# A change to a kernel

A Trainium2 kernel in raw Bass. Each change is traced through the code before it is run; then its result is given, and at the end why.

## The inputs

The reference program's inputs, by name, type and shape:

~~~text
x: float32 [2500, 256]
src: int32 [42500]
dst: int32 [42500]
edge_attr_256: float32 [42500, 256]
edge_attr_64: float32 [42500, 64]
edge_type_8: int32 [42500]
L0_gnn_W1: float32 [8, 256, 256]
L0_gnn_self_w1: float32 [256, 256]
L0_gnn_b1: float32 [256]
L0_gnn_W2: float32 [8, 256, 256]
L0_gnn_self_w2: float32 [256, 256]
L0_gnn_b2: float32 [256]
L1_gnn_W_edge: float32 [64, 64]
L1_gnn_W_n2m: float32 [128, 256]
L1_gnn_Wq: float32 [128, 128]
L1_gnn_bq: float32 [128]
L1_gnn_Wk: float32 [128, 128]
L1_gnn_bk: float32 [128]
L1_gnn_Wv: float32 [128, 128]
L1_gnn_bv: float32 [128]
L1_gnn_We: float32 [128, 64]
L1_gnn_Wskip: float32 [128, 128]
L1_gnn_bskip: float32 [128]
L1_gnn_Wbeta: float32 [1, 384]
L1_gnn_W_m2n: float32 [256, 128]
L2_gnn_W_l1: float32 [256, 256]
L2_gnn_b1: float32 [256]
L2_gnn_W_r1: float32 [256, 256]
L2_gnn_W_l2: float32 [256, 256]
L2_gnn_b2: float32 [256]
L2_gnn_W_r2: float32 [256, 256]
L3_gnn_W1: float32 [256, 256]
L3_gnn_b1: float32 [256]
L3_gnn_W2: float32 [256, 256]
L3_gnn_b2: float32 [256]
~~~

## The kernel

This version passes the check below. Parts that the changes do not touch are left out, as marked.

~~~python
import concourse.bass as bass
from concourse import mybir
from contextlib import ExitStack
F32 = mybir.dt.float32
BF16 = mybir.dt.bfloat16
I32 = mybir.dt.int32
ALU = mybir.AluOpType
ACT = mybir.ActivationFunctionType
AX = mybir.AxisListType
P = 128
N = 2500
E = 42500
D = 256
REL = 8
DM = 128
DR = 64
HEADS = 4
HC = DM // HEADS
NB = -(-N // P)
LAST = N - (NB - 1) * P
NPAD = NB * P
TILES = -(-E // P)
EP = TILES * P
COLS = TILES
CH = 3
TQ = TILES // CH
SLOTS = TILES + NB - 1
# ... lines 28 to 37 stand in the diff
WC = D + 1
SM_SCALE = float(HC) ** -0.5
BIASES = ["l0_b1", "l0_b2", "l1_qs", "l1_kv", "l2_b1", "l2_b2", "l3_b1", "l3_b2"]
EPS = 1e-5
SLOPE = 0.015
class At:
    def __init__(self, i, step, k):
        self.i, self.step, self.k = i, step, k
# ... lines 46 to 48 left out
    def of(self, ring):
        return self.k % ring
    @property
    def turn(self):
        return self.k // self.step if self.i is None else self.i + self.k // self.step
    def in_ring(self, ring):
        return self.k // ring if self.i is None else self.i * (self.step // ring) + self.k // ring
    def plus(self, d):
        return At(self.i, self.step, self.k + d)
def dyn(at):
    return bass.ds(at.n, 1)
def pipeline(eng, count, step, stages, beside=()):
    first, last = max(lead for lead, _ in stages), min(lead for lead, _ in stages)
# ... lines 62 to 65 left out
    for tick in range(-first, -last):
        for lead, body in stages:
# ... lines 68 to 76 left out
    for tick in range(turns * step - last, count - last):
        for lead, body in stages:
            if 0 <= tick + lead < count:
                body(At(None, step, tick + lead))
class Chain:
    def __init__(self, eng, sem):
        self.eng, self.sem, self.count, self.loop = eng, sem, 0, None
# ... lines 84 to 89 left out
    def step(self, ins):
        ins.then_inc(self.sem, 1)
        self.count += 1
    def link(self, ins):
        self.step(ins)
        self.after()
# ... lines 96 to 102 left out
def build(nc, a, out):
    top = ExitStack()
    def sb(name, shape, dt=F32, ctx=top):
        return ctx.enter_context(nc.sbuf_tensor(name, shape, dt))
    def sem(name):
        return top.enter_context(nc.semaphore(name))
    def dram(name, shape):
        return nc.dram_tensor(name, shape, F32, kind="Internal").ap()
    x = sb("x", [P, NB, D])
    h = sb("h", [P, NB, D])
    s = sb("s", [P, NB, D])
# ... lines 114 to 121 stand in the diff
    ones = sb("ones", [P, P])
    iota_s = sb("iota_s", [P, SLOTS])
    iota_t = sb("iota_t", [P, CH])
# ... lines 125 to 131 stand in the diff
    identb = sb("identb", [P, P], BF16)
    iota = sb("iota", [P, P])
    biases = sb("biases", [P, len(BIASES), D])
    small = sb("small", [P, 4, NB])
    ps = top.enter_context(nc.psum_tensor("ps", [P, 8, 512], F32))
    records = nc.dram_tensor("records", (EP, 4), I32, kind="Internal").ap()
    edge_sorted = dram("edge_sorted", (EP, DR + D))
    table0 = dram("table0", (NPAD * REL, D))
    table1 = dram("table1", (NPAD * REL, D))
    kv_table = dram("kv_table", (NPAD, 2 * DM))
    h_table = dram("h_table", (NPAD, D))
    h1_table = dram("h1_table", (NPAD, D))
# ... lines 144 to 153 stand in the diff
        with ExitStack() as ctx:
            first_next = sb("first_next", [P, 4], I32, ctx)
            block_of = sb("block_of", [P, COLS + 1], I32, ctx)
            block_f = sb("block_f", [P, COLS + 1], F32, ctx)
            breaks = sb("breaks", [P, COLS], F32, ctx)
            count = sb("count", [P, 1], F32, ctx)
            loaded, filled, iotas, x_cleared, x_loaded = (
                sem(f"in_{n}") for n in ("loaded", "filled", "iotas", "x_cleared", "x_loaded"))
            counted, total = sem("breaks_counted"), sem("breaks_total")
            with nc.Block() as block:
                @block.sync
                def _(sp):
                    sp.dma_start(rec_p[:, :, :].rearrange("p t c -> p (t c)"),
                                 a["records"][0:EP, :].rearrange("(p t) c -> p (t c)", p=P)).then_inc(loaded, 16)
                    sp.dma_start(first_next[:, :], a["records"][COLS:EP + 1:COLS, :]).then_inc(loaded, 16)
                    sp.wait_ge(x_cleared, 1)
                    sp.dma_start(x[:, 0:NB - 1, :], a["x"][0:(NB - 1) * P, :].rearrange("(b p) f -> p b f", p=P)).then_inc(x_loaded, 16)
                    sp.dma_start(x[0:LAST, NB - 1, :], a["x"][(NB - 1) * P:N, :]).then_inc(x_loaded, 16)
                    sp.dma_start(biases[:, :, :].rearrange("p k c -> p (k c)"), a["biases"].to_broadcast([P, len(BIASES) * D])).then_inc(x_loaded, 16)
                    load_weights(sp, w_rel, a["l0_w1"])
                    sp.wait_ge(x_loaded, 48)
                @block.gpsimd
                def _(pool):
                    pool.memset(x[:, NB - 1, :], 0.0).then_inc(x_cleared, 1)
                    pool.memset(ones[:, :], 1.0).then_inc(filled, 1)
                    pool.memset(ident[:, :], 1.0).then_inc(filled, 1)
                    pool.wait_ge(filled, 2)
                    pool.affine_select(out=ident[:, :], in_=ident[:, :], pattern=[[1, P]], compare_op=ALU.is_equal,
                                       fill=0.0, base=0, channel_multiplier=-1).then_inc(filled, 1)
                    pool.iota(iota[:, :], [[1, P]], 0, 0, allow_small_or_imprecise_dtypes=True).then_inc(iotas, 1)
                    pool.iota(iota_s[:, :], [[1, SLOTS]], 0, 0, allow_small_or_imprecise_dtypes=True).then_inc(iotas, 1)
                    pool.iota(iota_t[:, :], [[TQ, CH]], 0, 1, allow_small_or_imprecise_dtypes=True).then_inc(iotas, 1)
                @block.tensor
                def _(pe):
                    pe.wait_ge(filled, 3)
                    pe.wait_ge(counted, 1)
                    pe.matmul(ps[:, 0, 0:1], ones[:, :], count[:, :], start=True, stop=True).then_inc(total, 1)
                @block.vector
                def _(v):
# ... lines 193 to 199 stand in the diff
                    c.link(v.tensor_copy(block_f[:, :], block_of[:, :]))
                    c.link(v.tensor_tensor(breaks[:, :], block_f[:, 0:COLS], block_f[:, 1:], ALU.is_gt))
                    v.tensor_reduce(count[:, :], breaks[:, :], AX.X, ALU.add).then_inc(counted, 1)
                    v.wait_ge(total, 1)
                    c.step(v.tensor_scalar(unsorted[:, :], ps[0:1, 0, 0:1], 1.0, None, ALU.min))
    def sort_edges():
        RB = next(k for k in (3, 2, 1) if COLS % k == 0)
        BUCKETS = NB + 1
        with ExitStack() as ctx:
            block_of = sb("block_of2", [P, COLS], I32, ctx)
            block_f = sb("block_f2", [P, COLS], F32, ctx)
            hit, run, tmp, place, every = (sb(n, [P, COLS], F32, ctx) for n in ("hit", "run", "tmp", "place", "every"))
# ... lines 212 to 214 left out
            base = sb("base", [P, BUCKETS], F32, ctx)
            attr = sb("attr", [P, RB, DR + D], F32, ctx)
            rec = sb("rec", [P, RB, 4], I32, ctx)
            copied, tri_ready, totals_ready, prefix_ready, places_ready, rec_staged, tick = (
                sem(f"sort_{n}") for n in ("copied", "tri", "totals", "prefix", "places", "staged", "tick"))
# ... lines 220 to 225 left out
            with nc.Block() as block:
                @block.sync
                def _(sp):
# ... lines 229 to 233 left out
                    with sp.If(flag > 0):
                        columns = a["edge_attrs"].rearrange("(p t) f -> p t f", p=P)
# ... lines 236 to 275 left out
                def _(pe):
                    flag = is_unsorted(pe)
                    with pe.If(flag > 0):
                        pe.wait_ge(tri_ready, 1)
                        pe.wait_ge(totals_ready, 1)
                        pe.matmul(ps[:, 0, 0:BUCKETS], tri[:, :], tot[:, :], start=True, stop=True).then_inc(prefix_ready, 1)
                        pe.matmul(ps[:, 1, 0:BUCKETS], ones[:, :], tot[:, :], start=True, stop=True).then_inc(prefix_ready, 1)
                @block.vector
                def _(v):
                    flag = is_unsorted(v)
                    with v.If(flag > 0):
# ... lines 287 to 310 left out
                        v.tensor_copy(tmp[:, 0:1], place[:, 0:1]).then_inc(places_ready, 1)
    def make_slots():
        with ExitStack() as ctx:
            rt = sb("rt", [TQ, CH, P, 4], I32, ctx)
            first = sb("first", [TQ, CH], I32, ctx)
            start = sb("start", [TQ, CH], F32, ctx)
            fields = sb("fields", [TQ, 3, CH, P], F32, ctx)
            typ = sb("typ", [TQ, CH, P], F32, ctx)
            begun = sb("begun", [TQ, CH, SLOTS], F32, ctx)
# ... lines 320 to 327 stand in the diff
                    sp.dma_start(rt[:, :, :, :].rearrange("q c p f -> q c (p f)"),
                                 records.rearrange("(c q p) f -> q c (p f)", c=CH, q=TQ)).then_inc(loaded, 16)
                @block.tensor
                def _(pe):
                    pe.wait_ge(begun_ready, 1)
# ... lines 333 to 340 stand in the diff
                @block.vector
                def _(v):
                    c = chain
                    v.wait_ge(loaded, 16)
                    c.link(v.tensor_scalar(first[:, :], rt[:, :, 0, 0], LOG_P, None, ALU.logical_shift_right))
                    c.link(v.tensor_copy(start[:, :], first[:, :]))
                    c.link(v.tensor_scalar(start[:, :], start[:, :], float(NB - 1), None, ALU.min))
                    c.link(v.tensor_tensor(start[:, :], start[:, :], iota_t[0:TQ, :], ALU.add))
                    c.link(v.memset(start[0:1, 0:1], 1e9))
                    for k in range(CH):
                        ins = v.tensor_scalar(begun[:, k, :], iota_s[0:TQ, :], start[:, k:k + 1], None, ALU.is_ge)
                        c.step(ins) if k < CH - 1 else ins.then_inc(begun_ready, 1)
# ... lines 353 to 361 stand in the diff
                        ins = v.tensor_scalar(pick[:, k, :], tile[0:TQ, :], iota_t[0:TQ, k:k + 1], None, ALU.is_equal)
                        c.step(ins) if k < CH - 1 else ins.then_inc(pick_ready, 1)
# ... lines 364 to 375 stand in the diff
    stats = sb("stats", [P, NB, 6])
    x_measured, measured_tiles = sem("x_measured"), [0]
    normed, norm_tiles = sem("normed"), [0]
    def normalised(act, dest, b):
        return act.activation(dest, x[:, b, :].rearrange("p o c -> p (o c)"), ACT.Relu, bias=small[:, 3, b], scale=small[:, 2, b])
    def layernorm(name, write=True, measured=False, meanwhile=None, outputs=None):
        with ExitStack() as ctx:
# ... lines 383 to 385 left out
            with nc.Block() as block:
# ... lines 387 to 405 left out
                def _(act):
                    act.wait_ge(var_ready, nth)
                    act.activation(small[:, 1, :], small[:, 0, :], ACT.Sqrt).then_inc(std_ready, 1)
                    if write:
                        act.wait_ge(scale_ready, nth)
                        for b in range(NB):
                            act.activation(h[:, b, :], x[:, b, :], ACT.Relu, bias=small[:, 3, b:b + 1],
                                           scale=small[:, 2, b:b + 1]).then_inc(normed, 1)
                        norm_tiles[0] += NB
                if outputs is not None:
# ... lines 416 to 438 stand in the diff
    def onehot_maker(v, base):
# ... lines 440 to 465 stand in the diff
            act.wait_ge(added, base + t.plus(BANKS + 1).n)
            act.wait_ge(collected, base + t.plus(4).n)
            act.copy(into[:, block, 0:width], now[:, t.of(4):t.of(4) + 1, 0:width]).then_inc(collected, 1)
        return collect
    def clear_sums(v, base, into, width, cleared, count=2):
        if base == 0:
            v.sem_inc(added, BANKS)
            v.sem_inc(collected, 4)
        v.memset(now[:, 3, 0:width], 0.0).then_inc(cleared, 1)
        v.memset(into[:, :, 0:width], 0.0).then_inc(cleared, 1)
        v.wait_ge(cleared, count)
    tin_ready, turned_in, tin_turned = sem("tin_ready"), sem("tin_turned"), sem("turned_copied")
    multiplied = [sem(f"multiplied{k}") for k in range(5)]
# ... lines 479 to 485 left out
    def node_products(ctx, products):
        if not products:
            return (lambda sp: None), (), ()
        each, tiles, base = len(products), calls["tile"], calls[0]
# ... lines 490 to 495 left out
        work = {"pe": [], "dve": []}
# ... lines 497 to 499 left out
        def add_product(q, first, take, write):
            def before(i):
# ... lines 502 to 506 left out
            def turn_in(i):
                nc.tensor.wait_ge(tin_ready, before(i) + (tiles + 1))
                nc.tensor.wait_ge(tin_turned, before(i) + (tiles + 2))
                for k in range(2):
                    ins = nc.tensor.transpose(ps[:, turned_bank, k * P:(k + 1) * P], tin[:, k * P:(k + 1) * P], ident[:, :])
                ins.then_inc(turned_in, 1)
            def copy_turned(i):
                nc.vector.wait_ge(turned_in, before(i) + (tiles + 3))
                nc.vector.tensor_copy(tt[:, :], ps[:, turned_bank, 0:D]).then_inc(tin_turned, 1)
            def multiply(i):
                nc.tensor.wait_ge(weights_loaded, calls["weights"])
                nc.tensor.wait_ge(tin_turned, before(i) + (tiles + 3))
                nc.tensor.wait_ge(taken[0], before(i) + (base + 1))
                for k in range(2):
                    ins = nc.tensor.matmul(ps[:, product_bank, 0:D], tt[:, k * P:(k + 1) * P], weights[q][:, k, :],
                                           start=k == 0, stop=k == 1)
                ins.then_inc(multiplied[0], 1)
            def use_product(i):
                nc.vector.wait_ge(multiplied[0], before(i) + (base + 1))
# ... lines 526 to 531 stand in the diff
    gather_cleared, clearings = sem("gather_cleared"), [0]
    edge_in, tiles_loaded = [sem(f"edge_in{j}") for j in range(ERING)], [0]
    def load_tiles(sp, columns, buffer, used, base):
        flag = sp.value_load(unsorted[0:1, 0:1], min_val=0, max_val=1)
        def load_from(source):
            def load(t, wait):
                row = sp.value_load(tile_rows[0:1, dyn(t)])
                if wait and t.k % GRP == 0:
                    sp.wait_ge(used, base + t.plus(GRP - ERING).n)
                sp.dma_start(buffer[:, t.of(ERING), :], source[bass.ds(row, P), columns]).then_inc(edge_in[t.of(ERING)], 16)
            for j in range(ERING):
                load(At(None, ERING, j), False)
            with sp.Fori(1, SLOTS // ERING) as i:
                for j in range(ERING):
                    load(At(i, ERING, j), True)
        with sp.If(flag < 1):
# ... lines 548 to 566 stand in the diff
                    load(sp)
# ... lines 568 to 595 stand in the diff
            we_t = sb("we_t", [DR, DM], F32, ctx)
            w_e = sb("w_e", [DR, DM], F32, ctx)
            radial = sb("radial", [P, ERING, P], F32, ctx)
# ... lines 599 to 607 stand in the diff
                    sp.dma_start(w_edge[:, :], a["w_edge"]).then_inc(loaded, 16)
                    sp.dma_start(we_t[:, :], a["we_t"]).then_inc(loaded, 16)
                    load_weights(sp, w_rel, a["l0_w2"])
# ... lines 611 to 668 stand in the diff
                                      "mnew", "md", "r", "me", "ad", "p", "msg", "scaled"))
        e_got = [sem(f"att_e{g}") for g in range(GROUPS)]
        with ExitStack() as ctx:
            e_in = sb("e_in", [P, GROUPS, GRP, DM], F32, ctx)
            onehot_t = sb("onehot_t", [P, 8, P], F32, ctx)
            penalty = sb("penalty", [P, 8, P], BF16, ctx)
            kve = sb("kve", [P, 8, 2, DM], F32, ctx)
            prod = sb("prod", [P, 2, DM], F32, ctx)
# ... lines 677 to 686 left out
            with nc.Block() as block:
                @block.sync
                def _(sp):
                    for g in range(GROUPS):
                        sp.dma_start(e_in[:, g, :, :].rearrange("p s c -> p (s c)"), e_store[g * P:(g + 1) * P, :]).then_inc(e_got[g], 16)
                    with sp.Fori(1, SLOTS // RING) as i:
                        for g in range(GROUPS):
                            sp.wait_ge(kve_ready, (i - 1) * RING + (g + 1) * GRP)
                            sp.dma_start(e_in[:, g, :, :].rearrange("p s c -> p (s c)"),
# ... lines 696 to 706 stand in the diff
                                                bass.IndirectOffsetOnAxis(ap=cur[:, j:j + 1], axis=0)).then_inc(got[j], 16)
                    def add_edge_part(t):
                        pool.wait_ge(got[t.of(RING)], (t.turn + turn) * 16 + 16)
                        pool.wait_ge(e_got[t.of(RING) // GRP], t.turn * 16 + 16)
                        pool.wait_ge(msg_ready, t.plus(1).n)
                        e = e_in[:, t.of(RING) // GRP, t.of(GRP):t.of(GRP) + 1, :].to_broadcast([P, 2, DM])
                        pool.tensor_tensor(kve[:, t.of(8), :, :], ring[:, t.of(RING), 0:2 * DM].rearrange("p (a c) -> p a c", a=2),
                                           e, ALU.add).then_inc(kve_ready, 1)
                    def rescale(t):
                        pool.wait_ge(r_ready, t.plus(1).n)
                        pool.wait_ge(added, base + t.plus(BANKS).n)
                        pool.wait_ge(collected, base + t.plus(1).n)
# ... lines 719 to 723 left out
                def _(pe):
# ... lines 725 to 734 left out
                    def spread_scores(t):
# ... lines 736 to 741 left out
                        for head in range(HEADS):
                            ins = pe.matmul(bank[:, head * P:(head + 1) * P],
# ... lines 744 to 752 left out
                    def turn_onehot(t):
                        pe.wait_ge(hot, base + t.plus(1).n)
                        pe.wait_ge(pen_ready, t.plus(1).n)
                        pe.transpose(ps[:, 0, 0:P], onehot[:, t.of(RING), :], ident[:, :]).then_inc(turned, 1)
# ... lines 757 to 759 left out
                def _(act):
                    act.sem_inc(pen_ready, 1)
# ... lines 762 to 765 left out
                        act.wait_ge(ad_ready, t.plus(2).n)
                        act.activation(msg[:, t.of(4), :, HC], ad[:, t.of(4), :], ACT.Exp, scale=SM_SCALE).then_inc(p_ready, 1)
                    def copy_turned(t):
# ... lines 769 to 775 stand in the diff
                @block.vector
                def _(v):
                    clear_sums(v, base, acc, WM, cleared)
                    v.memset(mnew[:, 3, :], NEG).then_inc(mnew_ready, 1)
                    v.sem_inc(prod_ready, 2)
                    v.sem_inc(mx_ready, 2)
                    v.sem_inc(ad_ready, 1)
                    v.sem_inc(msg_ready, 8)
                    def multiply(t):
                        v.wait_ge(qx_ready, t.plus(1).n)
                        v.wait_ge(kve_ready, t.plus(1).n)
                        v.tensor_tensor(prod[:, t.of(2), :], kve[:, t.of(8), 0, :], ps[:, 2 + t.of(2), 0:DM], ALU.mult).then_inc(prod_ready, 1)
# ... lines 788 to 796 left out
                    def add(t):
# ... lines 798 to 819 left out
    def project(name, inputs, source, width, outs, weights=None, store=None, meanwhile=None, measure=False):
        kt = sum(w for _, w in inputs) // P
        tiles, stores = calls["tile"], calls["store"]
# ... lines 823 to 834 left out
        with ExitStack() as ctx:
# ... lines 836 to 838 left out
            with nc.Block() as block:
# ... lines 840 to 858 left out
                    def _(pool):
                        meanwhile(pool)
                def evacuate(eng, mine):
                    def body(t):
                        for k, (cols, engine, write, staged_out) in enumerate(outs):
                            if engine == mine:
                                eng.wait_ge(multiplied[k], chunk_done(k, t))
                                if staged_out:
                                    eng.wait_ge(stage_free[t.of(2)], (t.turn + stores) * 16 + 16)
                                write(eng, t, ps[:, bank(k, t), 0:cols]).then_inc(taken[k], 1)
                    return body
                @block.scalar
                def _(act):
                    if tiles == 0:
                        act.sem_inc(turned_in, 2)
                    def take_in(t):
                        act.wait_ge(turned_in, tiles + t.plus(1).n)
                        c = 0
                        for take, wide in inputs:
                            ins = take(act, dyn(t), tin[:, t.of(2), c:c + wide])
                            c += wide
                        ins.then_inc(tin_ready, 1)
                    pipeline(act, NB, 2, [(1, take_in), (0, evacuate(act, "act"))])
                @block.tensor
                def _(pe):
                    if calls["weights"]:
                        pe.wait_ge(weights_loaded, calls["weights"])
                    def turn_in(t):
                        pe.wait_ge(tin_ready, tiles + t.plus(1).n)
                        pe.wait_ge(tin_turned, tiles + t.plus(1).n)
                        for k in range(kt):
                            ins = pe.transpose(ps[:, t.of(2), k * P:(k + 1) * P], tin[:, t.of(2), k * P:(k + 1) * P], ident[:, :])
                        ins.then_inc(turned_in, 1)
                    def multiply(t):
                        pe.wait_ge(tin_turned, tiles + t.plus(3).n)
                        c = 0
                        for n, (cols, _, _, _) in enumerate(outs):
                            pe.wait_ge(taken[n], chunk_base[n] + t.plus(2 - copies).n)
                            for k in range(kt):
                                ins = pe.matmul(ps[:, bank(n, t), 0:cols], tt[:, t.of(2), k * P:(k + 1) * P], w[:, k, c:c + cols],
# ... lines 899 to 903 left out
                def _(v):
# ... lines 905 to 909 left out
                    def copy_turned(t):
                        v.wait_ge(turned_in, tiles + t.plus(3).n)
                        v.tensor_copy(tt[:, t.of(2), :], ps[:, t.of(2), 0:kt * P]).then_inc(tin_turned, 1)
# ... lines 913 to 936 left out
    def add_to_stage(other):
        def write(eng, t, psum):
            return eng.tensor_tensor(stage[:, t.of(2), 0:psum.shape[1]], psum, other[:, 0:psum.shape[1]], ALU.add)
        return write
    def on_all(fn):
        with nc.Block() as block:
# ... lines 943 to 949 stand in the diff
        with nc.Block() as block:
            @block.sync
            def _(sp):
                sp.dma_start(rows(table), array[:, :, 0:D]).then_inc(rows_written, 16)
                sp.wait_ge(rows_written, 16 * row_stores[0])
    def relational(layer, take, table, self_out=(), meanwhile=None):
        outs = [(2 * D, "dve" if k % 2 else "act", copy_to_stage(2 * k * D), True) for k in range(REL // 2)]
        project(f"rel{layer}", [(take, D)], None, (REL + 1) * D, outs + list(self_out), weights=w_rel,
                store=table.rearrange("(n r) f -> n (r f)", r=REL), meanwhile=meanwhile)
    def into(dest, other):
        return lambda v, b, psum: v.tensor_tensor(flat(dest, b), psum, flat(dest, b) if other is None else other, ALU.add)
    pool_added, pool_adds = sem("pool_added"), [0]
    def add_bias_to_x(name):
        def work(pool):
# ... lines 964 to 988 left out
    gather_sum(table1, 0, [(0, a["l0_w2"][:, REL * D:], lambda v, b, tin: v.tensor_scalar(tin[:, :], flat(h, b), 0.0, None, ALU.max),
                            into(x, None))],
               with_edges=True, loads=[(w_n2m, a["w_n2m"]), (w_cat, a["w_qskv_t"])])
# ... lines 992 to 1000 left out
            def _(pe):
                pe.wait_ge(weights_loaded, calls["weights"])
                for k in range(2):
                    pe.matmul(ps[:, k, :], w_n2m[:, 0, k * P:(k + 1) * P], w_cat[:, 0, :], start=True, stop=True).then_inc(product, 1)
            @block.scalar
            def _(act):
                for k in range(2):
                    act.wait_ge(product, k + 1)
                    act.copy(w_att[:, k, :], ps[:, k, :])
# ... lines 1010 to 1017 left out
        loaded, logit, sig = sem("beta_loaded"), sem("beta_logit"), sem("beta_sigmoid")
        with nc.Block() as block:
            @block.sync
            def _(sp):
                sp.dma_start(wbeta[:, :], a["wbeta"].to_broadcast([P, 3 * DM])).then_inc(loaded, 16)
            @block.scalar
            def _(act):
                act.wait_ge(logit, 1)
                act.activation(col[:, 3, :], col[:, 2, :], ACT.Sigmoid).then_inc(sig, 1)
# ... lines 1027 to 1076 left out
    before = norm_tiles[0]
# ... lines 1078 to 1098 left out
    of = {k: np.asarray(v) for k, v in inputs.items()}
# ... lines 1100 to 1108 left out
    features = np.concatenate([of["edge_attr_64"], of["edge_attr_256"]], axis=1)
# ... lines 1110 to 1128 left out
~~~

## The check

Each version is built for the chip and then run in the instruction-level simulator with its race detector on. The run must end, and the outputs must be finite and agree with the reference within bounds. A version can fail by a data race, a semaphore race, a deadlock, NaN or inf, wrong values, a read of memory that it has not written, or a refusal by the build. The simulator fills memory that was never written with NaN and refuses most reads of bytes that still belong to an earlier tile. The race detector takes semaphore waits and drains, with what follows from them, as order. Queue order serves between TensorE's matmuls and transposes, except in the row-tile case below; on another engine it does not order a compute instruction's write after an earlier compute instruction's read, whatever the distance. It also counts as data races, when nothing orders them, two engines on one PSUM bank and 32-partition quadrant, reads included; two matmuls from different row tiles of one tiling mode into one bank and quadrant; and two Pool instructions in which different Q7 cores both read or both write the same 16 partitions, the cores being counted from each operand's start partition. A wait on an engine's compute instruction covers its earlier compute instructions. Most reads of SBUF or PSUM bytes last written under another tensor's name are refused, padding included.

## Change 1, to the kernel above

~~~diff
--- before.py
+++ after.py
@@ -28,10 +28,14 @@
 RING = 16
 ERING = 8
 GRP = 4
+GRING = 32
+GSEMS = 16
+LEAD = GRING - NB
 TURNS = SLOTS // RING
 GROUPS = RING // GRP
 LOG_P = P.bit_length() - 1
 assert CH * TQ == TILES and TQ <= P and TURNS * RING == SLOTS
+assert GRING & (GRING - 1) == 0 and 0 < LEAD <= GSEMS and GRING >= RING
 NEG = -1e30
 FORGET = 4 * NEG
 HU = HC + 1
@@ -114,8 +118,10 @@
     sums = sb("sums", [P, NB, 2 * D])
     acc, esum = sums[:, :, 0:D], sums[:, :, D:]
     degree = sb("degree", [P, NB])
-    ring = sb("ring", [P, RING, D])
-    index = sb("index", [P, 2, SLOTS + RING])
+    ring = sb("ring", [P, GRING, D])
+    tile_index = sb("tile_index", [P, 2, TILES], I32)
+    ring_places = sb("ring_places", [1, SLOTS], I32)
+    index = sb("index", [P, SLOTS + RING])
     local = sb("local", [P, SLOTS])
     tile_rows = sb("tile_rows", [1, SLOTS], I32)
     unsorted = sb("unsorted", [1, 1], I32)
@@ -125,7 +131,7 @@
     blocks = sb("blocks", [1, SLOTS], I32)
     keep = sb("keep", [P, SLOTS])
     forget = sb("forget", [P, SLOTS])
-    now = sb("now", [P, 4, 2 * D])
+    now = sb("now", [P, 4, HEADS * HU])
     cur = sb("cur", [P, RING], I32)
     onehot = sb("onehot", [P, RING, P])
     ident = sb("ident", [P, P])
@@ -144,10 +150,13 @@
     e_store = dram("e_store", (SLOTS // GRP * P, GRP * DM))
     chain = Chain(nc.vector, sem("vector_chain"))
     got = [sem(f"got{j}") for j in range(RING)]
+    tile_got = [sem(f"tile_got{j}") for j in range(GSEMS)]
+    tiles_gathered = [0]
+    slot_hot, slot_summed, slot_added = sem("slot_hot"), sem("slot_product"), sem("slot_added")
+    slots_summed = [0]
     hot, summed, added, collected = sem("onehot_ready"), sem("slot_summed"), sem("sum_added"), sem("sum_collected")
     staged, gather_tick = sem("indices_staged"), sem("gather_tick")
     BANKS = 4
-    slots_done = [0]
     def rows(table):
         return table.rearrange("(b p) f -> p b f", p=P)
     def inspect():
@@ -193,7 +202,7 @@
                     c = chain
                     v.wait_ge(filled, 3)
                     c.step(v.tensor_copy(identb[:, :], ident[:, :]))
-                    c.step(v.memset(index[:, :, SLOTS:], 0.0))
+                    c.step(v.memset(index[:, SLOTS:], 0.0))
                     v.wait_ge(loaded, 32)
                     c.step(v.tensor_scalar(block_of[:, 0:COLS], rec_p[:, :, 0], LOG_P, None, ALU.logical_shift_right))
                     c.link(v.tensor_scalar(block_of[:, COLS:], first_next[:, 0:1], LOG_P, None, ALU.logical_shift_right))
@@ -320,8 +329,8 @@
             pick = sb("pick", [TQ, CH, SLOTS], F32, ctx)
             tile = sb("tile", [P, SLOTS], F32, ctx)
             block_f = sb("block_s", [P, SLOTS], F32, ctx)
-            loaded, begun_ready, tiles_ready, pick_ready, picked = (
-                sem(f"slots_{n}") for n in ("loaded", "begun", "tiles", "pick", "picked"))
+            loaded, begun_ready, tiles_ready, pick_ready, picked, fields_ready, turned = (
+                sem(f"slots_{n}") for n in ("loaded", "begun", "tiles", "pick", "picked", "fields", "turned"))
             with nc.Block() as block:
                 @block.sync
                 def _(sp):
@@ -333,8 +342,13 @@
                     for c in range(CH):
                         ins = pe.matmul(ps[:, 0, 0:SLOTS], ones[0:TQ, :], begun[:, c, :], start=c == 0, stop=c == CH - 1)
                     ins.then_inc(tiles_ready, 1)
+                    pe.wait_ge(fields_ready, 1)
+                    for k in range(2):
+                        for c in range(CH):
+                            ins = pe.matmul(ps[:, 4 + k, c * TQ:(c + 1) * TQ], fields[:, k, c, :], ident[0:TQ, 0:TQ], start=True, stop=True)
+                        ins.then_inc(turned, 1)
                     pe.wait_ge(pick_ready, 1)
-                    for k in range(3):
+                    for k in (1, 2):
                         for c in range(CH):
                             ins = pe.matmul(ps[:, 1 + k, 0:SLOTS], fields[:, k, c, :], pick[:, c, :], start=c == 0, stop=c == CH - 1)
                         ins.then_inc(picked, 1)
@@ -353,9 +367,9 @@
                     c.step(v.tensor_copy(fields[:, 1, :, :], rt[:, :, :, 1]))
                     c.step(v.tensor_copy(fields[:, 2, :, :], rt[:, :, :, 0]))
                     c.link(v.tensor_copy(typ[:, :, :], rt[:, :, :, 2]))
-                    c.step(v.scalar_tensor_tensor(fields[:, 0, :, :].rearrange("q c p -> q (c p)"),
-                                                  fields[:, 1, :, :].rearrange("q c p -> q (c p)"), float(REL),
-                                                  typ[:, :, :].rearrange("q c p -> q (c p)"), ALU.mult, ALU.add))
+                    v.scalar_tensor_tensor(fields[:, 0, :, :].rearrange("q c p -> q (c p)"),
+                                           fields[:, 1, :, :].rearrange("q c p -> q (c p)"), float(REL),
+                                           typ[:, :, :].rearrange("q c p -> q (c p)"), ALU.mult, ALU.add).then_inc(fields_ready, 1)
                     v.wait_ge(tiles_ready, 1)
                     c.link(v.tensor_copy(tile[:, :], ps[:, 0, 0:SLOTS]))
                     for k in range(CH):
@@ -364,12 +378,16 @@
                     c.link(v.tensor_tensor(block_f[:, :], iota_s[:, :], tile[:, :], ALU.subtract))
                     c.step(v.tensor_copy(blocks[:, :], block_f[0:1, :]))
                     c.step(v.tensor_scalar(tile_rows[:, :], tile[0:1, :], float(P), None, ALU.mult))
+                    c.link(v.tensor_copy(ring_places[:, :], tile[0:1, :]))
+                    c.step(v.tensor_scalar(ring_places[:, :], ring_places[:, :], GRING - 1, None, ALU.bitwise_and))
                     c.step(v.memset(keep[:, 0:1], 0.0))
                     c.link(v.tensor_tensor(keep[:, 1:], block_f[:, 1:], block_f[:, 0:SLOTS - 1], ALU.is_equal))
                     c.step(v.tensor_scalar(forget[:, :], keep[:, :], 1.0, -FORGET, ALU.subtract, ALU.mult))
-                    v.wait_ge(picked, 3)
-                    c.step(v.tensor_copy(index[:, 0, 0:SLOTS], ps[:, 1, 0:SLOTS]))
-                    c.step(v.tensor_copy(index[:, 1, 0:SLOTS], ps[:, 2, 0:SLOTS]))
+                    v.wait_ge(turned, 2)
+                    c.step(v.tensor_copy(tile_index[:, 0, :], ps[:, 4, 0:TILES]))
+                    c.step(v.tensor_copy(tile_index[:, 1, :], ps[:, 5, 0:TILES]))
+                    v.wait_ge(picked, 2)
+                    c.step(v.tensor_copy(index[:, 0:SLOTS], ps[:, 2, 0:SLOTS]))
                     c.step(v.scalar_tensor_tensor(local[:, :], block_f[:, :], -float(P), ps[:, 3, 0:SLOTS], ALU.mult, ALU.add))
     var_ready, std_ready, scale_ready = sem("var_ready"), sem("std_ready"), sem("scale_ready")
     norms = [0]
@@ -416,23 +434,23 @@
                     @block.sync
                     def _(sp):
                         outputs(sp)
-    def gather_rows(pool, table, first_turn):
-        with pool.Fori(0, SLOTS // RING) as i:
-            for g in range(GROUPS):
-                pool.wait_ge(staged, i * GROUPS + (first_turn // TURNS * (TURNS + 1) * GROUPS + g + 1))
-                pool.sem_inc(gather_tick, 1)
-                for j in range(g * GRP, (g + 1) * GRP):
-                    pool.indirect_dma_start(ring[:, j, 0:table.shape[1]], None, table,
-                                            bass.IndirectOffsetOnAxis(ap=cur[:, j:j + 1], axis=0)).then_inc(got[j], 16)
-    def index_stager(act, column, used, base):
+    def gather_rows(pool, table, column):
+        base, rows_before = slots_summed[0], tiles_gathered[0]
+        for t in range(TILES):
+            if t >= GRING:
+                pool.wait_ge(slot_summed, base + t - LEAD)
+            n = rows_before + t
+            pool.indirect_dma_start(ring[:, t % GRING, 0:table.shape[1]], None, table,
+                                    bass.IndirectOffsetOnAxis(ap=tile_index[:, column, t:t + 1], axis=0)).then_inc(tile_got[n % GSEMS], 16)
+    def index_stager(act, used, base):
         for g in range(GROUPS):
-            act.copy(cur[:, g * GRP:(g + 1) * GRP], index[:, column, g * GRP:(g + 1) * GRP]).then_inc(staged, 1)
+            act.copy(cur[:, g * GRP:(g + 1) * GRP], index[:, g * GRP:(g + 1) * GRP]).then_inc(staged, 1)
         def stage(t):
             if t.k % GRP == GRP - 1:
                 act.wait_ge(used, base + t.plus(1).n)
                 g = t.of(RING) // GRP
                 act.copy(cur[:, g * GRP:(g + 1) * GRP],
-                         index[:, column, bass.ds(t.plus(RING - GRP + 1).n, GRP)]).then_inc(staged, 1)
+                         index[:, bass.ds(t.plus(RING - GRP + 1).n, GRP)]).then_inc(staged, 1)
         return stage
     def slot_block(eng, t):
         return bass.ds(eng.value_load(blocks[0:1, dyn(t)]), 1)
@@ -440,26 +458,29 @@
         def make_onehot(t):
             v.tensor_scalar(onehot[:, t.of(RING), :], iota[:, :], local[:, dyn(t)], None, ALU.is_equal).then_inc(hot, 1)
         return make_onehot
-    def slot_summer(pe, base, turn, more=None):
-        def sum_slot(t):
-            pe.wait_ge(got[t.of(RING)], (t.turn + turn) * 16 + 16)
-            pe.wait_ge(hot, base + t.plus(1).n)
-            pe.wait_ge(added, base + t.plus(1).n)
-            columns = [(0, ring[:, t.of(RING), 0:D])]
-            if more is not None:
-                columns.append((D, more(t)))
-            for c, values in columns:
-                ins = pe.matmul(ps[:, t.of(BANKS), c:c + values.shape[-1]], onehot[:, t.of(RING), :], values, start=True, stop=True)
-            ins.then_inc(summed, 1)
-        return sum_slot
-    def slot_adder(v, base, width):
-        def add_slot(t):
-            v.wait_ge(summed, base + t.plus(1).n)
-            v.wait_ge(added, base + t.plus(BANKS).n)
-            v.wait_ge(collected, base + t.plus(1).n)
-            v.scalar_tensor_tensor(now[:, t.of(4), 0:width], now[:, (t.k - 1) % 4, 0:width], keep[:, dyn(t)],
-                                   ps[:, t.of(BANKS), 0:width], ALU.mult, ALU.add).then_inc(added, 1)
-        return add_slot
+    def make_slot_onehot(v, s):
+        v.tensor_scalar(onehot[:, s % RING, :], iota[:, :], local[:, s:s + 1], None, ALU.is_equal).then_inc(slot_hot, 1)
+    def sum_slot(pe, base, rows_before, s, more=None):
+        if s < TILES:
+            n = rows_before + s
+            pe.wait_ge(tile_got[n % GSEMS], (n // GSEMS + 1) * 16)
+        place = bass.ds(pe.value_load(ring_places[0:1, s:s + 1]), 1)
+        pe.wait_ge(slot_hot, base + s + 1)
+        if base + s >= BANKS:
+            pe.wait_ge(slot_added, base + s + 1 - BANKS)
+        ins = pe.matmul(ps[:, s % BANKS, 0:D], onehot[:, s % RING, :], ring[:, place, 0:D].rearrange("p o c -> p (o c)"),
+                        start=True, stop=True)
+        if more is not None:
+            values = more(s)
+            ins = pe.matmul(ps[:, s % BANKS, D:D + values.shape[-1]], onehot[:, s % RING, :], values, start=True, stop=True)
+        ins.then_inc(slot_summed, 1)
+    def add_slot(v, base, into, width, s):
+        block = bass.ds(v.value_load(blocks[0:1, s:s + 1]), 1)
+        target = into[:, block, 0:width].rearrange("p o c -> p (o c)")
+        v.wait_ge(slot_summed, base + s + 1)
+        if base + s:
+            v.wait_ge(slot_added, base + s)
+        v.tensor_tensor(target, ps[:, s % BANKS, 0:width], target, ALU.add).then_inc(slot_added, 1)
     def slot_collector(act, base, into, width):
         def collect(t):
             block = slot_block(act, t)
@@ -526,6 +547,7 @@
                 write(nc.vector, bass.ds(i, 1), ps[:, product_bank, 0:D]).then_inc(taken[0], 1)
             work["pe"] += [(first + 1, turn_in), (first + 4, multiply)]
             work["dve"] += [(first, take_in), (first + 3, copy_turned), (first + 7, use_product)]
+        assert NB * RING <= SLOTS
         for q, (first, _, take, write) in enumerate(products):
             add_product(q, first, take, write)
         return load, work["pe"], work["dve"]
@@ -548,19 +570,24 @@
             load_from(a["edge_attrs"])
         with sp.If(flag > 0):
             load_from(edge_sorted)
+    def beside_slot(work, s):
+        for tick, body in work:
+            if s % RING == tick and s // RING < NB:
+                body(s // RING)
+    def pass_done():
+        slots_summed[0] += SLOTS
+        tiles_gathered[0] += TILES
     def gather_sum(table, column, products=(), with_edges=False, loads=()):
         width = 2 * D if with_edges else D
-        turn, base = slots_done[0] // RING, slots_done[0]
-        slots_done[0] += SLOTS
-        clearings[0] += 2
+        base, rows_before = slots_summed[0], tiles_gathered[0]
         with ExitStack() as ctx:
             load, pe_work, v_work = node_products(ctx, products)
             features = sb("features", [P, ERING, D], F32, ctx) if with_edges else None
             before = tiles_loaded[0] * 16
             tiles_loaded[0] += SLOTS // ERING if with_edges else 0
-            def edge_features(t):
-                nc.tensor.wait_ge(edge_in[t.of(ERING)], t.in_ring(ERING) * 16 + (before + 16))
-                return features[:, t.of(ERING), :]
+            def edge_features(s):
+                nc.tensor.wait_ge(edge_in[s % ERING], s // ERING * 16 + (before + 16))
+                return features[:, s % ERING, :]
             with nc.Block() as block:
                 @block.sync
                 def _(sp):
@@ -568,28 +595,31 @@
                     for dest, source in loads:
                         load_weights(sp, dest, source)
                     if with_edges:
-                        load_tiles(sp, slice(DR, DR + D), features, summed, base)
+                        load_tiles(sp, slice(DR, DR + D), features, slot_summed, base)
                 @block.gpsimd
                 def _(pool):
-                    gather_rows(pool, table, turn)
-                @block.scalar
-                def _(act):
-                    stager = index_stager(act, column, summed, base)
-                    act.wait_ge(gather_cleared, clearings[0])
-                    pipeline(act, SLOTS, RING, [(0, stager), (-1, slot_collector(act, base, sums, width))])
+                    gather_rows(pool, table, column)
                 @block.tensor
                 def _(pe):
-                    pipeline(pe, SLOTS, RING, [(0, slot_summer(pe, base, turn, edge_features if with_edges else None))], pe_work)
+                    for s in range(SLOTS):
+                        sum_slot(pe, base, rows_before, s, edge_features if with_edges else None)
+                        beside_slot(pe_work, s)
                 @block.vector
                 def _(v):
-                    clear_sums(v, base, sums, width, gather_cleared, clearings[0])
-                    pipeline(v, SLOTS, RING, [(2, onehot_maker(v, base)), (0, slot_adder(v, base, width))], v_work)
+                    chain.link(v.memset(sums[:, :, 0:width], 0.0))
+                    make_slot_onehot(v, 0)
+                    make_slot_onehot(v, 1)
+                    for s in range(SLOTS):
+                        if s + 2 < SLOTS:
+                            make_slot_onehot(v, s + 2)
+                        add_slot(v, base, sums, width, s)
+                        beside_slot(v_work, s)
+        pass_done()
     def gather_sum_and_project_edges(table, column):
-        turn, base = slots_done[0] // RING, slots_done[0]
-        slots_done[0] += SLOTS
+        base, rows_before = slots_summed[0], tiles_gathered[0]
         tiles_loaded[0] += SLOTS // ERING
-        cleared, loaded, turned, copied, projected, kept, w_product, w_ready = (
-            sem(f"edge_{n}") for n in ("cleared", "w_loaded", "turned", "turned_copied", "projected", "kept", "w_product", "w_ready"))
+        loaded, turned, copied, projected, kept, w_product, w_ready = (
+            sem(f"edge_{n}") for n in ("w_loaded", "turned", "turned_copied", "projected", "kept", "w_product", "w_ready"))
         stored = [sem(f"edge_stored{g}") for g in range(2)]
         with ExitStack() as ctx:
             w_edge = sb("w_edge", [DR, DR], F32, ctx)
@@ -599,9 +629,6 @@
             attr_t = sb("attr_t", [DR, 4, P], F32, ctx)
             e_out = sb("e_out", [P, 2, 2, GRP * DM], F32, ctx)
             PAIR = 2 * GRP
-            def pair_rows(t):
-                first = t.i * (RING // GRP * P) + t.k // PAIR * 2 * P if t.i is not None else t.k // PAIR * 2 * P
-                return bass.ds(first, 2 * P)
             with nc.Block() as block:
                 @block.sync
                 def _(sp):
@@ -611,58 +638,69 @@
                     load_tiles(sp, slice(0, P), radial, turned, 0)
                 @block.gpsimd
                 def _(pool):
-                    gather_rows(pool, table, turn)
+                    gather_rows(pool, table, column)
                 @block.tensor
                 def _(pe):
                     pe.wait_ge(loaded, 32)
                     pe.matmul(ps[0:DR, 7, 0:DM], w_edge[:, :], we_t[:, :], start=True, stop=True).then_inc(w_product, 1)
                     pe.wait_ge(w_ready, 1)
-                    def turn_attr(t):
-                        pe.wait_ge(edge_in[t.of(ERING)], t.in_ring(ERING) * 16 + 16)
-                        pe.wait_ge(copied, t.plus(1).n)
-                        pe.transpose(ps[:, 4 + t.of(2), 0:P], radial[:, t.of(ERING), :], ident[:, :]).then_inc(turned, 1)
-                    def project_attr(t):
-                        pe.wait_ge(copied, t.plus(3).n)
-                        pe.wait_ge(kept, t.plus(1).n)
-                        pe.matmul(ps[:, 6 + t.of(2), 0:DM], attr_t[:, t.of(4), :], w_e[:, :],
+                    def turn_attr(s):
+                        pe.wait_ge(edge_in[s % ERING], s // ERING * 16 + 16)
+                        if s >= 2:
+                            pe.wait_ge(copied, s - 1)
+                        pe.transpose(ps[:, 4 + s % 2, 0:P], radial[:, s % ERING, :], ident[:, :]).then_inc(turned, 1)
+                    def project_attr(s):
+                        pe.wait_ge(copied, s + 1)
+                        if s >= 2:
+                            pe.wait_ge(kept, s - 1)
+                        pe.matmul(ps[:, 6 + s % 2, 0:DM], attr_t[:, s % 4, :], w_e[:, :],
                                   start=True, stop=True).then_inc(projected, 1)
-                    pipeline(pe, SLOTS, RING, [(2, turn_attr), (0, project_attr),
-                                               (0, slot_summer(pe, base, turn, lambda t: ones[:, 0:1]))])
+                    turn_attr(0)
+                    turn_attr(1)
+                    for s in range(SLOTS):
+                        if s + 2 < SLOTS:
+                            turn_attr(s + 2)
+                        project_attr(s)
+                        sum_slot(pe, base, rows_before, s, lambda s: ones[:, 0:1])
                 @block.scalar
                 def _(act):
                     act.wait_ge(w_product, 1)
                     act.copy(w_e[:, :], ps[0:DR, 7, 0:DM]).then_inc(w_ready, 1)
-                    stager = index_stager(act, column, summed, base)
-                    act.wait_ge(cleared, 2)
+                    def copy_turned(s):
+                        act.wait_ge(turned, s + 1)
+                        if s >= 4:
+                            act.wait_ge(projected, s - 3)
+                        act.copy(attr_t[:, s % 4, :], ps[0:DR, 4 + s % 2, 0:P]).then_inc(copied, 1)
+                    def keep_projected(s):
+                        act.wait_ge(projected, s + 1)
+                        g = s // PAIR % 2
+                        if s % PAIR == 0 and s >= 2 * PAIR:
+                            act.wait_ge(stored[g], s // (2 * PAIR) * 16)
+                        act.copy(e_out[:, g, s // GRP % 2, s % GRP * DM:(s % GRP + 1) * DM], ps[:, 6 + s % 2, 0:DM]).then_inc(kept, 1)
+                        if s % PAIR == PAIR - 1:
+                            act.wait_ge(kept, s + 1)
+                            first = s // PAIR * 2 * P
+                            act.dma_start(e_store[first:first + 2 * P, :].rearrange("(g p) n -> p g n", g=2), e_out[:, g, :, :]).then_inc(stored[g], 16)
+                    copy_turned(0)
+                    copy_turned(1)
+                    for s in range(SLOTS):
+                        if s + 2 < SLOTS:
+                            copy_turned(s + 2)
+                        keep_projected(s)
                     for g in range(2):
-                        act.sem_inc(stored[g], 16)
-                    def store(t):
-                        if t.k % PAIR == PAIR - 1:
-                            g = t.k // PAIR % 2
-                            act.wait_ge(kept, t.plus(3).n)
-                            act.dma_start(e_store[pair_rows(t), :].rearrange("(g p) n -> p g n", g=2), e_out[:, g, :, :]).then_inc(stored[g], 16)
-                    pipeline(act, SLOTS, RING, [(0, stager), (0, store), (-1, slot_collector(act, base, sums, WC))])
-                    for g in range(2):
-                        act.wait_ge(stored[g], 16 * (SLOTS // PAIR // 2 + 1))
+                        act.wait_ge(stored[g], 16 * (SLOTS // PAIR // 2))
                 @block.vector
                 def _(v):
-                    clear_sums(v, base, sums, WC, cleared)
-                    v.sem_inc(copied, 2)
-                    v.sem_inc(kept, 2)
-                    def copy_turned(t):
-                        v.wait_ge(turned, t.plus(1).n)
-                        v.tensor_copy(attr_t[:, t.of(4), :], ps[0:DR, 4 + t.of(2), 0:P]).then_inc(copied, 1)
-                    def keep_projected(t):
-                        v.wait_ge(projected, t.plus(1).n)
-                        if t.k % PAIR == 0:
-                            v.wait_ge(stored[t.k // PAIR % 2], t.in_ring(2 * PAIR) * 16 + 16)
-                        v.tensor_copy(e_out[:, t.k // PAIR % 2, t.k // GRP % 2, t.of(GRP) * DM:(t.of(GRP) + 1) * DM],
-                                      ps[:, 6 + t.of(2), 0:DM]).then_inc(kept, 1)
-                    pipeline(v, SLOTS, RING, [(2, onehot_maker(v, base)), (2, copy_turned), (0, keep_projected),
-                                              (0, slot_adder(v, base, WC))])
+                    chain.link(v.memset(sums[:, :, 0:WC], 0.0))
+                    make_slot_onehot(v, 0)
+                    make_slot_onehot(v, 1)
+                    for s in range(SLOTS):
+                        if s + 2 < SLOTS:
+                            make_slot_onehot(v, s + 2)
+                        add_slot(v, base, sums, WC, s)
+        pass_done()
     def attention():
-        turn, base = slots_done[0] // RING, slots_done[0]
-        slots_done[0] += SLOTS
+        turn, base = 0, 0
         (cleared, turned, ot_ready, pen_ready, qx_ready, kve_ready, prod_ready, alpha_ready, scored, mx_ready,
          mnew_ready, md_ready, r_ready, me_ready, ad_ready, p_ready, msg_ready, scaled) = (
             sem(f"att_{n}") for n in ("cleared", "turned", "ot", "pen", "qx", "kve", "prod", "alpha", "scored", "mx",
@@ -696,11 +734,10 @@
                                          e_store[bass.ds(i * (P * GROUPS) + g * P, P), :]).then_inc(e_got[g], 16)
                 @block.gpsimd
                 def _(pool):
-                    groups = turn // TURNS * (TURNS + 1) * GROUPS
                     def gather(t):
                         if t.k % GRP == 0:
                             at = t.i * GROUPS if t.i is not None else 0
-                            pool.wait_ge(staged, at + (groups + t.k // GRP + 1))
+                            pool.wait_ge(staged, at + (t.k // GRP + 1))
                             pool.sem_inc(gather_tick, 1)
                         j = t.of(RING)
                         pool.indirect_dma_start(ring[:, j, 0:2 * DM], None, kv_table,
@@ -769,7 +806,7 @@
                         act.wait_ge(turned, t.plus(1).n)
                         act.copy(onehot_t[:, t.of(8), :], ps[:, 0, 0:P]).then_inc(ot_ready, 1)
                         act.activation(penalty[:, t.of(8), :], ps[:, 0, 0:P], ACT.Copy, scale=-NEG, bias=NEG).then_inc(pen_ready, 1)
-                    stager = index_stager(act, 1, kve_ready, 0)
+                    stager = index_stager(act, kve_ready, 0)
                     act.wait_ge(cleared, 2)
                     pipeline(act, SLOTS, RING, [(4, copy_turned), (1, stager), (-8, slot_collector(act, base, acc, WM)),
                                                 (-4, weights), (-1, old_factor)])
@@ -943,7 +980,7 @@
             @block.vector
             def _(v):
                 fn(chain, v)
-    stage = ring[:, :, :].rearrange("p r c -> p (r c)").rearrange("p (j n) -> p j n", j=2)
+    stage = ring[:, 0:RING, :].rearrange("p r c -> p (r c)").rearrange("p (j n) -> p j n", j=2)
     rows_written, row_stores = sem("rows_written"), [0]
     def store_rows(table, array):
         row_stores[0] += 1
~~~

### Trace

1. Hunks in order.
- Constants: adds `GRING`, `GSEMS`, `LEAD` and an assert.
- Buffers: `ring` goes to 32 places, `index` loses its column axis, and `tile_index` and `ring_places` are new.
- `now` shrinks to `HEADS * HU` columns.
- Semaphores: 16 `tile_got`, `slot_hot`, `slot_summed` and `slot_added` are new; `slots_done` goes.
- `inspect` clears the one-column `index` tail.
- `make_slots`: PE turns `fields` into PSUM banks 4 and 5, picks only banks 2 and 3, and adds `fields_ready` and `turned`.
- `gather_rows` becomes an unrolled loop over tiles; `index_stager` loses its column.
- Slot helpers are unrolled and add directly into `sums`.
- `gather_sum` and the edge variant drop the stager and collector. The edge variant moves `copy_turned` and `keep_projected` to ScalarE.
- `attention` uses turn and base 0. `stage` takes `ring[:, 0:RING, :]`.

2. Numbers. NB = 20, TILES = 333, TQ = 111, SLOTS = 333 + 19 = 352 = 22 * 16, and LEAD = 32 - 20 = 12. The asserts hold: 32 is a power of two, 0 < 12 <= 16, 32 >= 16. `NB * RING` = 320 <= 352 also holds.

3. `make_slots`. Are the turned indices correct and ready?
- `fields` column 1 is stepped, then `c.link` on `typ` waits before `scalar_tensor_tensor(...).then_inc(fields_ready, 1)`. PE waits for 1.
- Each matmul has lhsT [111, 128] and rhs `ident[0:TQ, 0:TQ]`, giving [128, 111]. Three chunks fill columns 0..332 of banks 4 and 5. The records view `(c q p)` makes column c*111+q tile c*111+q.
- DVE waits for `turned` 2, then for `picked` 2 before reading banks 2 and 3, which are `1 + k` for k = 1 and 2. The old third pick is gone and the wait count follows.
- `ring_places` is an int32 copy of a linked `tile`, linked again before the `bitwise_and` with 31. The operands are legal SBUF integers, as in the 32-bit shift earlier. This closes with the right values.

4. Ring reuse. Can gather t overwrite a tile still needed?
- Slot s uses tile s - block, with block 0..19. Tile t-32 is last used at slot t-32+19 = t-13 at the latest.
- `pool.wait_ge(slot_summed, base + t - LEAD)` means slots 0..t-13 are done.
- At t = 32 the wait is base+20, and tile 0 is last used by slot 19. At t = 332 it is base+320, so slot 319 is done, and tile 300 is last used by slot 319 at most.
- Reuse is safe provided each slot's wait really covers its tile.

5. Does a slot wait for the right tile? Slot s waits for tile s, and its actual tile is at most s. An earlier tile was waited for by an earlier PE slot. Slots 333..351 need tiles up to 332, already waited for. Deadlock over this pair does not arise: slot s needs tile s, which needs only slots through s-13.

6. The semaphore of those gathers. Are two gathers in flight on one `tile_got`?
- The increment is `.then_inc(tile_got[n % GSEMS], 16)`, and the only throttle is `if t >= GRING: pool.wait_ge(...)`.
- First pass, rows_before = 0: t = 0 increments `tile_got[0]`, and t = 16 increments `tile_got[0]` too. Nothing on Pool waits between them, since 16 < 32.
- PE at s = 0 runs `pe.wait_ge(tile_got[0], 16)`. The sixteen +1 posts for tile 0 and those for tile 16 go to the same counter, with no order between tile 16's increments and that wait.
- The Trainium skill's DMA page states that the engines finish independently. With two DMAs in flight on one semaphore, a wait for the first one's total can pass on early completions of the second. It asks for one semaphore per in-flight slot.
- The same holds for tiles 1..15 with 17..31, and at the start of each later pass. There rows_before = 333 gives n = 333 and 349, both n % 16 = 13, and PE waits for (333 // 16 + 1) * 16 = 336 while the second may already add.

7. Does anything else order them in a middle trip? At t = 48 the Pool wait is base+36, so slot 35 is done and tile 32, the previous user of that semaphore, was waited for. For t >= 32 the gap of 13 is under 16, and this is what `LEAD <= GSEMS` protects. The first 32 gathers skip the wait, so the assert does not cover them. Pool queue order is issue order only, and two DMAs through one engine are not ordered on completion. The suspicion stands for t = 16..31.

8. Slot summing on PE and DVE.
- Slot 4 reuses bank 0 after `slot_added` >= base+1, which is slot 0's add. Slot 351 waits for base+348, so slot 347 in the same bank is added.
- `onehot` place (s+2) % 16 was last read by matmul s-14. DVE has by then passed `slot_summed` >= base+s in add s-1.
- `add_slot` waits for the preceding add, so the read and write of `sums` are ordered, and `chain.link` on the memset covers the first.
- For widths 257 and 512, two matmuls go to disjoint columns of one bank, each `start=True` with no accumulation.

9. Edge variant.
- `turn_attr(s)` waits for `copied` s-1, so bank 4+s%2 was read by copy s-2. `project_attr(s)` waits for `kept` s-1, covering bank 6+s%2.
- `copy_turned(s)` waits for `projected` s-3, so `attr_t` place s%4 is free.
- `e_out` group 0 is reused at s = 16 after `stored[0]` >= 16. The final wait is 16 * 22 = 352, with 22 stores per group.
- Bank 7 is first read for `w_e` before PE passes `w_ready`. No cycle appears among PE, ScalarE and DVE. The DMA waits for `kept` s+1 on its own engine's copies.

10. Attention. `got`, `staged`, `hot`, `added` and `collected` are now used there only, so base 0 and `turn` 0 match if it is called once. `index_stager(act, kve_ready, 0)` reads the former column 1, which `index` now holds. `now` has width 132, and the printed calls use `WM`, whose definition is left out.

11. Space. Net growth per partition is 16384 - 6080 - 1472 + 2664 + 1408 = 12904 bytes. Several buffers are left out, so the total cannot be formed; some risk of refusal remains. The unrolled `value_load` calls carry some unknown builder risk.

12. Weighing. The one fault followed to its end is step 6: gathers t and t+16 of the first 32 share `tile_got[t % 16]` while both are in flight, and PE waits for a partial total. It is present in every gather pass on every schedule as an unordered increment against a wait. Data races on `ring` would follow only from it. The forecast is a semaphore race in the first gather pass, with a space refusal as the lesser alternative.

Verdict before the run: it fails with a semaphore race (chance of passing: 22 in 100).

### Result

The version failed with a semaphore race.

~~~text
SemaphoreRace: PE (I-2595) waits for semaphore $117 tile_got0 >= 16, which can be met by Pool (I-1281) (incremented it to 16) and also by Pool (I-1329) (incremented it to 32): on hardware the wait may pass after either.
~~~

## Trying a fix

Step 6 found it: Pool (I-1281) is the gather of tile 0 and Pool (I-1329) that of tile 16, both on `tile_got0`, awaited by PE (I-2595) at 16. `if t >= GRING` starts the throttle 16 gathers late; the semaphore needs it from `GSEMS`, and `LEAD < GSEMS` strictly.

~~~diff
--- before.py
+++ after.py
@@ -36,5 +36,5 @@
 LOG_P = P.bit_length() - 1
 assert CH * TQ == TILES and TQ <= P and TURNS * RING == SLOTS
-assert GRING & (GRING - 1) == 0 and 0 < LEAD <= GSEMS and GRING >= RING
+assert GRING & (GRING - 1) == 0 and 0 < LEAD < GSEMS <= GRING and GRING >= RING
 NEG = -1e30
 FORGET = 4 * NEG
@@ -438,5 +438,5 @@
         base, rows_before = slots_summed[0], tiles_gathered[0]
         for t in range(TILES):
-            if t >= GRING:
+            if t >= GSEMS:
                 pool.wait_ge(slot_summed, base + t - LEAD)
             n = rows_before + t
~~~

Gather 16 now waits for `base + 4`, so PE has passed its wait for tile 0; every gather t from 16 on follows PE's wait for tile t-16. Slot s still needs only tile s, which needs slots up to s-13, so no deadlock arises. Later passes start after the earlier block's waits. No buffer or semaphore is added. The remaining risk is a second fault hidden in the unrolled passes or attention. Chance of passing: 82 in 100.

The patched version passed the check.

The run confirms that starting the throttle at `GSEMS` closes the race; the patched version was not run on a chip. It cures the fault but waits for more than it must: t = 16 waits for four slots, where slot 0 would do, and each of t = 16..31 waits for three slots more than its semaphore needs. The stricter assert already holds with `LEAD` = 12, so the run does not test it.

## Why change 1 failed

The rule is in the Trainium skill's DMA page: a DMA's engines finish independently, so two DMAs in flight must not share a semaphore on which a wait counts only the first of them. Before the change `ring` had 16 places and `got` 16 semaphores, and `stage` refilled `cur` only after `used` had counted the slots of that group. The wait that freed a place thus also covered its semaphore. A chip would be exposed too: the page reports stale partitions seen on trn2.

The trace in hindsight. The forecast was right, and step 6 decided it. Step 7 rightly limits the fault to t = 16..31 of each pass: from t = 32 on the wait covers slot t - 13, and hence tile t - 16.

Two details are wrong. In step 3 the pick that is gone is the first, k = 0, not the third. In step 7 the bound `LEAD <= GSEMS` is one too loose: the wait covers slots through t - `LEAD` - 1, so `LEAD` = 16 would pass the assert and leave tile t - 16 uncovered.

Steps 10 and 11 rested partly on left-out lines, `WM` and the space total. The patched version keeps the buffers, the width of `now` and the unrolled `value_load` calls, so those doubts are settled for the build and the simulator only.

To carry over. When DMAs rotate over fewer semaphores than there are buffer places, check that each issue is ordered after the wait for the previous DMA on its own semaphore, or after that DMA's full completion count. Check the opening trips in particular, where a guard sized for buffer reuse is skipped.
